# A change to a kernel

A Trainium2 kernel in Tile. Each change is traced through the code before it is run; then its result is given, and at the end why.

## The inputs

The reference program's inputs, by name, type and shape:

~~~text
x: float32 [16, 48, 48, 96]
L0_conv_in_proj_w: float32 [384, 96]
L0_conv_conv_w: float32 [3, 3, 1, 192]
L0_conv_conv_b: float32 [192]
L0_conv_x_proj_w: float32 [4, 38, 192]
L0_conv_dt_proj_w: float32 [4, 192, 6]
L0_conv_dt_proj_b: float32 [4, 192]
L0_conv_A_log: float32 [4, 192, 16]
L0_conv_Ds: float32 [4, 192]
L0_conv_out_proj_w: float32 [96, 192]
L0_conv_e1_w: float32 [384, 192]
L0_conv_e1_b: float32 [384]
L0_conv_bn1_g: float32 [384]
L0_conv_bn1_b: float32 [384]
L0_conv_bn1_m: float32 [384]
L0_conv_bn1_v: float32 [384]
L0_conv_e2_w: float32 [3, 3, 1, 384]
L0_conv_e2_b: float32 [384]
L0_conv_bn2_g: float32 [384]
L0_conv_bn2_b: float32 [384]
L0_conv_bn2_m: float32 [384]
L0_conv_bn2_v: float32 [384]
L0_conv_e3_w: float32 [96, 384]
L0_conv_e3_b: float32 [96]
L0_conv_se1_w: float32 [48, 96]
L0_conv_se1_b: float32 [48]
L0_conv_se2_w: float32 [96, 48]
L0_conv_se2_b: float32 [96]
L0_ffn_W1: float32 [384, 96]
L0_ffn_b1: float32 [384]
L0_ffn_W2: float32 [96, 384]
L0_ffn_b2: float32 [96]
L1_conv_in_proj_w: float32 [384, 96]
L1_conv_conv_w: float32 [192, 1, 3, 3]
L1_conv_conv_b: float32 [192]
L1_conv_x_proj_w: float32 [4, 38, 192]
L1_conv_dt_proj_w: float32 [4, 192, 6]
L1_conv_dt_proj_b: float32 [4, 192]
L1_conv_A_logs: float32 [768, 16]
L1_conv_Ds: float32 [768]
L1_conv_out_norm_g: float32 [192]
L1_conv_out_norm_b: float32 [192]
L1_conv_out_proj_w: float32 [96, 192]
L1_ffn_W1: float32 [384, 96]
L1_ffn_b1: float32 [384]
L1_ffn_W2: float32 [96, 384]
L1_ffn_b2: float32 [96]
~~~

## The kernel

This version passes the check below. Parts that the changes do not touch are left out, as marked.

~~~python
# ... lines 1 to 5 stand in the diff
from concourse import mybir
from concourse._compat import with_exitstack
# ... lines 8 to 14 stand in the diff
AX = mybir.AxisListType
NB = 16
HW = 48
L = HW * HW
DM = 96
DI = 192
NS = 16
DR = 6
NT = L // 128
HID = 384
PW = HW + 2
SUB = 384
CH = 2 * SUB
NCH = L // CH
ND = 32
NG = 4
GROUPS = NS // NG
STEPS = 2 * NCH * 12 * GROUPS
SHARE = (1, 0, 0, 0)
_P = np.arange(128)
KK = np.stack([np.zeros(128, int), (_P >= 64).astype(int), np.ones(128, int)])
DD = np.stack([_P, np.where(_P < 64, 128 + _P, _P), np.where(_P < 64, _P, 64 + _P)])
DB = 128 + _P % 64
class Pack:
    def __init__(self):
        self.at, self.n, self.parts = {}, 0, []
    def add(self, name, a):
        a = np.asarray(a)
        a = a.reshape(a.shape[0], -1)
        self.at[name] = (self.n, a.shape[1], a.shape[0])
        self.n += a.shape[1]
        self.parts.append(a)
    def array(self):
        out = np.zeros((128, self.n), np.float32)
        for (at, width, rows), a in zip(self.at.values(), self.parts):
            out[:rows, at : at + width] = a
        return out
def pack_scan(pk, t, in_proj_w, conv_w, conv_b, x_proj_w, dt_proj_w, dt_proj_b, a_log, ds, out_w):
# ... lines 53 to 55 left out
    pk.add(t + "wza", wt[:, DI : DI + 128])
    pk.add(t + "wzb", wt[:, DI + 128 :])
    pk.add(t + "cw", np.concatenate([conv_w[:128], conv_w[DB]], 1))
    pk.add(t + "cb", np.stack([conv_b[:128], conv_b[DB]], 1))
    wbc = np.zeros((128, 3, 4, NS, 2), np.float32)
    wdt = np.zeros((128, 3, 4, DR), np.float32)
    dtw = np.zeros((4, DR, 2, 3, 128), np.float32)
    vec = np.zeros((128, 2, 3), np.float32)
    dsv = np.zeros((128, 2, 3), np.float32)
    al = np.zeros((ND, NG, 2, 3, 4, GROUPS), np.float32)
    for pair in range(2):
        for j in range(3):
            k = 2 * pair + KK[j]
            rows = x_proj_w[k, :, DD[j]]
            for kk in range(2):
                on = KK[j] == kk
                wdt[on, j, 2 * pair + kk] = rows[on, :DR]
                wbc[on, j, 2 * pair + kk, :, 0] = rows[on, DR : DR + NS]
                wbc[on, j, 2 * pair + kk, :, 1] = rows[on, DR + NS :]
                dtw[2 * pair + kk, :, pair, j, on] = dt_proj_w[k, DD[j]][on]
            vec[:, pair, j] = dt_proj_b[k, DD[j]]
            dsv[:, pair, j] = ds[k, DD[j]]
            rates = a_log[k, DD[j]].reshape(4, ND, GROUPS, NG)
            al[:, :, pair, j] = rates.transpose(1, 3, 0, 2)
    pk.add(t + "wbc", wbc)
    pk.add(t + "wdt", wdt)
    pk.add(t + "dtw", dtw.reshape(4 * DR, -1))
    pk.add(t + "dtb", vec)
    pk.add(t + "ds", dsv)
# ... lines 85 to 89 left out
def folds():
    f = np.zeros((ND, NG, 4, 4, ND), np.float32)
    for i in range(4):
        for d in range(ND):
# ... lines 94 to 96 left out
    return ap.rearrange("p (q f) -> p q f", f=SUB)
def img(ap, w=HW):
    return ap.rearrange("p (h w) -> p h w", w=w)
def swapped(ap):
    return ap.rearrange("p (w h) -> p h w", h=HW)
NQ = L // SUB
PQ = SUB // HW
TQ = SUB // 128
class Net:
    def __init__(self, ctx, tc, wpack, at, b2, ffw):
        self.tc, self.nc = tc, tc.nc
        nc = self.nc
        pool = lambda name, **kw: ctx.enter_context(tc.tile_pool(name=name, **kw))
        self.const = pool("const", bufs=1)
        self.dram = pool("dram", bufs=1, space=bass.MemoryType.DRAM)
        self.small = pool("small", bufs=2)
# ... lines 113 to 120 stand in the diff
        self.w = self.const.tile([128, wpack.shape[1]], F32, name="wpack_sb")
        self.at = at
        half = wpack.shape[1] // 2
        nc.sync.dma_start(self.w[:, :half], wpack[:, :half])
        nc.scalar.dma_start(self.w[:, half:], wpack[:, half:])
        self.ident = self.const.tile([128, 128], F32, name="ident")
        make_identity(nc, self.ident)
        self.ones = self.const.tile([128, 128], F32, name="ones")
        nc.vector.memset(self.ones, 1.0)
        self.eps = {}
        for e in (1e-6, 1e-5):
            self.eps[e] = self.const.tile([128, 1], F32, name=f"eps{len(self.eps)}")
            nc.vector.memset(self.eps[e], e)
        self.a, self.skip = {}, {}
        for t in ("l0", "l1"):
            a = self.const.tile([128, 2 * 12 * GROUPS], F32, name=t + "_a")
            nc.scalar.activation(a, self.get(t + "al"), AF.Exp)
# ... lines 138 to 140 left out
            dv = self.get(t + "ds")
# ... lines 142 to 146 left out
        for t, bias in (("bn1", "e1b"), ("bn2", "e2b")):
            s = self.const.tile([128, 3], F32, name=t + "_s")
            nc.scalar.activation(s, self.get(t + "v"), AF.Sqrt, bias=self.eps[1e-5])
            nc.vector.reciprocal(s, s)
            nc.vector.tensor_tensor(s, s, self.get(t + "g"), ALU.mult)
            b = self.const.tile([128, 3], F32, name=t + "_b")
            nc.vector.tensor_tensor(b, self.get(bias), self.get(t + "m"), ALU.subtract)
            nc.vector.tensor_tensor(b, b, s, ALU.mult)
            nc.vector.tensor_tensor(b, b, self.get(t + "b"), ALU.add)
            self.bn[t] = (s, b)
        self.ow1 = {}
        for v, name in (("g", "ong"), ("b", "onb")):
            for i, half in enumerate("ab"):
                n = (128, 64)[i]
                o = self.const.tile([n, DM], F32, name=f"ow{half}{v}")
                nc.vector.tensor_scalar_mul(o, self.get("l1ow" + half), self.get(name)[:n, i : i + 1])
                self.ow1[v, half] = o
        self.ff = {}
        for i, t in enumerate(("l0", "l1")):
            st = self.bigt([128, HID + 3 * DM], "st")
            nc.sync.dma_start(st, ffw[:, i])
            w8 = self.const.tile([128, HID + 3 * DM], F8, name=t + "_w8")
            nc.vector.tensor_copy(w8, st, saturate=False)
            b8 = self.small.tile([128, 3], F8, name="b8")
            nc.vector.tensor_copy(b8, self.get(t + "b1"), saturate=False)
            b1 = self.const.tile([128, 3], F32, name=t + "_b1")
            nc.vector.tensor_copy(b1, b8)
            b2s = self.small.tile([128, DM], F32, name="b2s")
            nc.scalar.dma_start(b2s, b2[i : i + 1, :].broadcast_to([128, DM]))
            b28 = self.small.tile([128, DM], F8, name="b28")
            nc.vector.tensor_copy(b28, b2s, saturate=False)
            b2q = self.const.tile([128, DM], F16, name=t + "_b2")
            nc.vector.tensor_copy(b2q, b28)
            self.ff[t] = (w8, b1, b2q)
        self.taps = {}
        for name, w, at in (
# ... lines 183 to 189 left out
        ):
            dg = self.one.tile([128, 9, 128], F32, name="dg")
            for k in range(9):
                nc.vector.tensor_scalar_mul(dg[:, k, :], self.ident, self.get(w)[:, at + k : at + k + 1])
            d = self.dram.tile([128, 9 * 128], F32, name="taps_" + name)
            nc.sync.dma_start(d, dg.rearrange("p k m -> p (k m)"))
            self.taps[name] = d
        self.s = []
        for i in range(2):
            d = lambda name, shape: self.dram.tile(shape, F32, name=f"{name}_{i}")
            self.s.append(
                {
                    "x": d("x", [128, NT * DM]),
                    "xt": d("xt", [DM, L]),
                    "u": [d(f"u{j}", [128, L]) for j in range(3)],
                    "y": [d(f"y{j}", [128, L]) for j in range(3)],
                    "bc": d("bc", [4 * NS, NCH * 2 * CH]),
# ... lines 207 to 213 stand in the diff
    def bigt(self, shape, name, dt=F32):
# ... lines 215 to 252 stand in the diff
        p = self.bigt([128, PW * PW], name)
        nc.gpsimd.memset(p[:, : PW + 1], 0.0)
        sides = p[:, PW - 1 : PW - 1 + PW * (PW - 1)].rearrange("p (r w) -> p r w", w=PW)
        nc.gpsimd.memset(sides[:, :, 0:2], 0.0)
        nc.gpsimd.memset(p[:, PW * (PW - 1) :], 0.0)
# ... lines 258 to 268 stand in the diff
                nc.tensor.matmul(
                    img(o[:, :SUB]),
                    lhsT=dg[:, k, :],
                    rhs=img(p, PW)[:, PQ * q + i : PQ * q + i + PQ, j : j + HW],
# ... lines 273 to 315 stand in the diff
                    nc.scalar.activation(
                        swapped(u[2][64:])[:, PQ * q : PQ * q + PQ, :],
                        img(o[64:, :SUB]),
# ... lines 319 to 422 stand in the diff
                        lhsT=self.skip[t][:, j, :] if pair == 0 else self.ident,
                        rhs=first[:, q * SUB : (q + 1) * SUB],
# ... lines 425 to 492 stand in the diff
        s1, b1 = self.bn["bn1"]
# ... lines 494 to 547 stand in the diff
                for k, (y, w) in enumerate(terms):
                    nc.tensor.matmul(
                        o[:, i * DM : (i + 1) * DM],
                        lhsT=y[:, at : at + 128],
                        rhs=w,
# ... lines 553 to 558 stand in the diff
                nc.vector.tensor_tensor(xq, o[:, : TQ * DM], xq, ALU.add)
            else:
                for i in range(TQ):
                    at = TQ * q + i
                    nc.vector.scalar_tensor_tensor(
                        xq[:, i, :],
                        o[:, i * DM : (i + 1) * DM],
                        scale[:, at : at + 1],
                        xq[:, i, :],
# ... lines 568 to 590 stand in the diff
                nc.tensor.matmul(
                    o[:, i : i + 1],
                    lhsT=sq[:, i * 128 : (i + 1) * 128],
                    rhs=self.ones[: sq.shape[0], 0:1],
                    start=(k == 0),
# ... lines 596 to 603 stand in the diff
    def feed_forward(self, t, x):
        nc = self.nc
# ... lines 606 to 657 stand in the diff
        yield from self.before("l1", s, x)
    def final(self, i, out):
        nc, s = self.nc, self.s[i]
        ya, yb = yield from self.merge(s)
# ... lines 662 to 684 stand in the diff
    net = Net(ctx, tc, wpack, at, b2, ffw)
# ... lines 686 to 704 stand in the diff
        ("l0", i["L0_conv_conv_w"].reshape(9, DI).T, "A_log", "Ds"),
        ("l1", i["L1_conv_conv_w"].reshape(DI, 9), "A_logs", "Ds"),
    ):
        g = lambda n: i[f"L{t[1]}_conv_{n}"]
        pack_scan(
            pk,
            t,
            g("in_proj_w"),
            cw,
            g("conv_b"),
            g("x_proj_w"),
            g("dt_proj_w"),
            g("dt_proj_b"),
            g(al).reshape(4, DI, NS),
            g(ds).reshape(4, DI),
            g("out_proj_w"),
        )
        pk.add(t + "b1", cols(i[f"L{t[1]}_ffn_b1"]))
    g = lambda n: i[f"L0_conv_{n}"]
    for t in ("bn1", "bn2"):
        for v in "gbmv":
            pk.add(t + v, cols(g(f"{t}_{v}")))
    pk.add("e1b", cols(g("e1_b")))
    pk.add("e2b", cols(g("e2_b")))
    pk.add("e1a", g("e1_w").T[:128])
    pk.add("e1c", g("e1_w").T[128:])
    pk.add("e2w", g("e2_w").reshape(9, 3, 128).transpose(2, 1, 0))
    pk.add("e3w", g("e3_w").T.reshape(3, 128, DM).transpose(1, 0, 2))
# ... lines 733 to 741 left out
    for k in range(2):
        ffw[:DM, k, :HID] = i[f"L{k}_ffn_W1"].T
        ffw[:, k, HID:] = i[f"L{k}_ffn_W2"].T.reshape(3, 128, DM).transpose(1, 0, 2).reshape(128, 3 * DM)
    b2 = np.stack([i["L0_ffn_b2"], i["L1_ffn_b2"]])
    return pk, ffw, b2
def kernel(**inputs):
    import concourse.bacc as bacc
    from concourse.bass_utils import run_bass_kernel_spmd
    i = {k: np.asarray(v) for k, v in inputs.items()}
    pk, ffw, b2 = packed(i)
    x = np.ascontiguousarray(i["x"]).reshape(NB, L, DM)
    arrays = {
        "in_x_dram": x,
        "in_wpack_dram": pk.array(),
        "in_b2_dram": b2,
        "in_ffw_dram": ffw,
        "in_fold_dram": folds(),
    }
    nc = bacc.Bacc("TRN2", target_bir_lowering=False, num_devices=1)
    ap = {
        n: nc.dram_tensor(n, a.shape, mybir.dt.from_np(a.dtype), kind="ExternalInput").ap()
        for n, a in arrays.items()
    }
    out = nc.dram_tensor("out_0_dram", (NB, L, DM), F32, kind="ExternalOutput").ap()
    with tile.TileContext(nc) as tc:
        metaformer_kernel(
# ... lines 768 to 770 left out
            pk.at,
# ... lines 772 to 777 left out
    return r.results[0]["out_0_dram"].reshape(NB, HW, HW, DM)
~~~

## The check

Each version is built for the chip and then run in the instruction-level simulator with its race detector on. The run must end, and the outputs must be finite and agree with the reference within bounds. A version can fail by a data race, a semaphore race, a deadlock, NaN or inf, wrong values, a read of memory that it has not written, or a refusal by the build. The simulator fills memory that was never written with NaN and refuses most reads of bytes that still belong to an earlier tile. Tile gives a tile its slot at its first write; tiles of one tag take their slots in the order in which the code first writes them, while other ready work may be reordered; a deadlock over slots is found when the kernel is built. The race detector takes semaphore waits and drains, with what follows from them, as order. Queue order serves between TensorE's matmuls and transposes, except in the row-tile case below; on another engine it does not order a compute instruction's write after an earlier compute instruction's read, whatever the distance. It also counts as data races, when nothing orders them, two engines on one PSUM bank and 32-partition quadrant, reads included; two matmuls from different row tiles of one tiling mode into one bank and quadrant; and two Pool instructions in which different Q7 cores both read or both write the same 16 partitions, the cores being counted from each operand's start partition. A wait on an engine's compute instruction covers its earlier compute instructions. Most reads of SBUF or PSUM bytes last written under another tensor's name are refused, padding included.

## Change 1, to the kernel above

~~~diff
--- before.py
+++ after.py
@@ -1,5 +1,7 @@
+import collections
+import inspect
+import itertools
 from contextlib import ExitStack
-import ml_dtypes
 import numpy as np
 import concourse.bass as bass
 import concourse.tile as tile
@@ -8,7 +10,6 @@
 from concourse.masks import make_identity
 F32 = mybir.dt.float32
 F16 = mybir.dt.float16
-BF16 = mybir.dt.bfloat16
 F8 = mybir.dt.float8e5
 AF = mybir.ActivationFunctionType
 ALU = mybir.AluOpType
@@ -113,8 +114,7 @@
         self.sw = pool("sw", bufs=2)
         self.ps = pool("ps", bufs=2, space=bass.MemoryType.PSUM)
         self.psy = pool("psy", bufs=1, space=bass.MemoryType.PSUM)
-        self.xp = pool("xp", bufs=1)
-        self.big = pool("big", bufs=5)
+        self.big = pool("big", bufs=6)
         self.one = pool("one", bufs=1)
         self.work = pool("work", bufs=2)
         self.pq = pool("pq", bufs=2, space=bass.MemoryType.PSUM)
@@ -207,7 +207,6 @@
                     "dd": {(p, j): d(f"dd{p}{j}", [128, NCH * 2 * CH]) for p in range(2) for j in range(3)},
                 }
             )
-        self.turn = 0
     def get(self, name):
         at, width, rows = self.at[name]
         return self.w[:rows, at : at + width]
@@ -215,38 +214,81 @@
         return self.big.tile(shape, dt, name=name, tag="big")
     def pst(self, name="pst"):
         return self.pq.tile([128, 512], F32, name=name, tag="pq")
+    def piped(self, n, weight, *stages):
+        vals = [None] * n
+        for t in range(n + len(stages) - 1):
+            for k in reversed(range(len(stages))):
+                q = t - k
+                if 0 <= q < n:
+                    r = stages[k](q, vals[q])
+                    if inspect.isgenerator(r):
+                        r = yield from r
+                    vals[q] = r
+            yield weight if t < n else 1
+    def columns(self, weight, put, *terms):
+        nc = self.nc
+        def product(q, _):
+            o = self.pst()
+            for k, (w, y) in enumerate(terms):
+                nc.tensor.matmul(
+                    o[: w.shape[1], :SUB],
+                    lhsT=w,
+                    rhs=y[:, q * SUB : (q + 1) * SUB],
+                    start=(k == 0),
+                    stop=(k == len(terms) - 1),
+                )
+            return o
+        yield from self.piped(NQ, weight, product, put)
     def norm(self, x, eps):
         nc = self.nc
+        third = NT // 3
+        wide = [128, third, DM]
         m = self.small.tile([128, NT], F32, name="m")
         nc.vector.tensor_reduce(m, x, AX.X, ALU.add)
         nc.vector.tensor_scalar_mul(m, m, 1.0 / DM)
+        yield 3
         xm = self.bigt([128, NT, DM], "xm")
-        nc.gpsimd.tensor_tensor(xm, x, m.unsqueeze(2).broadcast_to([128, NT, DM]), ALU.subtract)
-        yield 6
+        for i in range(3):
+            at = slice(i * third, (i + 1) * third)
+            nc.gpsimd.tensor_tensor(
+                xm[:, at], x[:, at], m[:, at].unsqueeze(2).broadcast_to(wide), ALU.subtract
+            )
+            yield 2
+        yield 3
         sq = self.bigt([128, NT, DM], "sq")
         nc.scalar.activation(sq, xm, AF.Square)
+        yield 4
         s = self.small.tile([128, NT], F32, name="s")
         nc.vector.tensor_reduce(s, sq, AX.X, ALU.add)
-        yield 2
+        yield 3
         nc.scalar.activation(s, s, AF.Sqrt, bias=self.eps[eps], scale=1.0 / DM)
+        yield 5
         r = self.small.tile([128, NT], F32, name="r")
         nc.vector.reciprocal(r, s)
-        nc.gpsimd.tensor_tensor(xm, xm, r.unsqueeze(2).broadcast_to([128, NT, DM]), ALU.mult)
-        yield 4
+        yield 3
+        for i in range(3):
+            at = slice(i * third, (i + 1) * third)
+            nc.gpsimd.tensor_tensor(
+                xm[:, at], xm[:, at], r[:, at].unsqueeze(2).broadcast_to(wide), ALU.mult
+            )
+            yield 2
+        yield 3
         return xm
     def channels_first(self, xn, dt, name):
         nc = self.nc
         xt = self.bigt([DM, L], name, dt)
-        for q in range(NQ):
+        def turned(q, _):
             p = self.pst()
             for i in range(TQ):
                 nc.tensor.transpose(p[:DM, i * 128 : (i + 1) * 128], xn[:, TQ * q + i, :], self.ident)
+            return p
+        def put(q, p):
             out = xt[:, q * SUB : (q + 1) * SUB]
             if dt == F32:
                 nc.scalar.copy(out, p[:DM, :SUB])
             else:
                 nc.vector.tensor_copy(out, p[:DM, :SUB], saturate=False)
-            yield 1
+        yield from self.piped(NQ, 1.5, turned, put)
         return xt
     def padded(self, name):
         nc = self.nc
@@ -258,11 +300,13 @@
         return p
     def inside(self, p, q):
         return img(p, PW)[:, 1 + PQ * q : 1 + PQ + PQ * q, 1 : 1 + HW]
-    def conv(self, p, name, done):
-        nc = self.nc
+    def diagonals(self, name):
         dg = self.one.tile([128, 9, 128], F32, name="dg")
-        nc.sync.dma_start(dg.rearrange("p k m -> p (k m)"), self.taps[name])
-        for q in range(NQ):
+        self.nc.sync.dma_start(dg.rearrange("p k m -> p (k m)"), self.taps[name])
+        return dg
+    def conv(self, p, dg, put):
+        nc = self.nc
+        def nine(q, _):
             o = self.pst()
             for k in range(9):
                 i, j = divmod(k, 3)
@@ -273,43 +317,41 @@
                     start=(k == 0),
                     stop=(k == 8),
                 )
-            yield 6
-            done(q, o)
-            yield 0.8
+                if k in (1, 3, 5):
+                    yield 1.5
+            return o
+        yield from self.piped(NQ, 2, nine, put)
     def before(self, t, s, x):
         nc = self.nc
         xn = yield from self.norm(x, 1e-6)
         xt = yield from self.channels_first(xn, F32, "xt")
-        nc.scalar.dma_start(s["xt"], xt)
+        nc.sync.dma_start(s["xt"], xt)
         u = [None] * 3
         cb = self.get(t + "cb")
         for name, half in (("wxa", "a"), ("wxb", "b")):
+            dg = self.diagonals(t + half)
             p = self.padded(name)
-            for q in range(NQ):
-                o = self.pst()
-                nc.tensor.matmul(
-                    o[:, :SUB], lhsT=self.get(t + name), rhs=xt[:, q * SUB : (q + 1) * SUB], start=True, stop=True
-                )
+            def pixels(q, o):
                 nc.scalar.copy(self.inside(p, q), img(o[:, :SUB]))
-                yield 0.7
+            yield from self.columns(1.5, pixels, (self.get(t + name), xt))
             if half == "a":
                 u[0] = self.bigt([128, L], "u0")
-                def done(q, o):
+                def put(q, o):
                     nc.scalar.activation(
                         u[0][:, q * SUB : (q + 1) * SUB], o[:, :SUB], AF.Identity, bias=cb[:, 0:1]
                     )
-                yield from self.conv(p, t + half, done)
+                yield from self.conv(p, dg, put)
                 nc.scalar.activation(u[0], u[0], AF.Silu)
-                yield 1
+                yield 5
                 u[1] = self.bigt([128, L], "u1")
                 nc.scalar.copy(swapped(u[1][64:]), img(u[0][64:]))
-                yield 1
+                yield 3
                 u[2] = self.bigt([128, L], "u2")
                 nc.scalar.copy(swapped(u[2][:64]), img(u[0][:64]))
-                nc.scalar.dma_start(s["u"][0], u[0])
-                yield 1
+                nc.sync.dma_start(s["u"][0], u[0])
+                yield 3
             else:
-                def done(q, o):
+                def put(q, o):
                     nc.scalar.activation(
                         u[1][:64, q * SUB : (q + 1) * SUB], o[:64, :SUB], AF.Identity, bias=cb[:64, 1:2]
                     )
@@ -319,104 +361,116 @@
                         AF.Identity,
                         bias=cb[64:, 1:2],
                     )
-                yield from self.conv(p, t + half, done)
+                yield from self.conv(p, dg, put)
                 nc.scalar.activation(u[1][:64], u[1][:64], AF.Silu)
                 nc.scalar.activation(u[2][64:], u[2][64:], AF.Silu)
-                yield 1
+                yield 7
                 for j in (1, 2):
-                    nc.scalar.dma_start(s["u"][j], u[j])
+                    nc.sync.dma_start(s["u"][j], u[j])
         wbc = self.get(t + "wbc").rearrange("p (j m) -> p j m", j=3)
         wdt = self.get(t + "wdt").rearrange("p (j m) -> p j m", j=3)
         dts = self.bigt([4 * DR, L], "dts")
-        for c in range(NCH):
-            row = self.work.tile([128, CH], F32, name="row", tag="w3")
-            for q in range(2):
-                cs = slice(c * CH + q * SUB, c * CH + (q + 1) * SUB)
-                for w, m in ((wdt, 4 * DR), (wbc, 128)):
-                    o = self.pst()
-                    for j in range(3):
-                        nc.tensor.matmul(
-                            o[:m, :SUB], lhsT=w[:, j, :], rhs=u[j][:, cs], start=(j == 0), stop=(j == 2)
-                        )
-                    out = dts[:, cs] if m < 128 else row[:, q * SUB : (q + 1) * SUB]
-                    nc.scalar.copy(out, o[:m, :SUB])
-                    yield 2
-            to = s["bc"].rearrange("r (c w f) -> r c w f", c=NCH, w=2)[:, c]
-            nc.scalar.dma_start(to, row)
+        def put(q, o):
+            nc.scalar.copy(dts[:, q * SUB : (q + 1) * SUB], o[: 4 * DR, :SUB])
+        yield from self.columns(2, put, *((wdt[:, j, :], u[j]) for j in range(3)))
+        rows = {}
+        def put(q, o):
+            c, half = divmod(q, 2)
+            if half == 0:
+                rows[c] = self.work.tile([128, CH], F32, name="row", tag="w3")
+            nc.scalar.copy(rows[c][:, half * SUB : (half + 1) * SUB], o[:, :SUB])
+            if half == 1:
+                to = s["bc"].rearrange("r (c w f) -> r c w f", c=NCH, w=2)[:, c]
+                nc.sync.dma_start(to, rows[c])
+        yield from self.columns(2, put, *((wbc[:, j, :], u[j]) for j in range(3)))
         dtw = self.get(t + "dtw").rearrange("p (a m) -> p a m", m=128)
+        def inputs(pair, j, dl):
+            to = s["dd"][pair, j].rearrange("p (c w f) -> p c w f", c=NCH, w=2)
+            nc.sync.dma_start(to[:, :, 0, :], dl.rearrange("p (c f) -> p c f", c=NCH))
+            for c in range(NCH):
+                du = self.work.tile([128, CH], F32, name="du", tag="w3")
+                cs = slice(c * CH, (c + 1) * CH)
+                nc.gpsimd.tensor_tensor(du, dl[:, cs], u[j][:, cs], ALU.mult)
+                nc.sync.dma_start(to[:, c, 1, :], du)
+                yield 2
+        done = None
         for pair in range(2):
             for j in range(3):
                 col = 3 * pair + j
                 dl = self.bigt([128, L], "dl")
-                for q in range(NQ):
-                    o = self.pst()
-                    cs = slice(q * SUB, (q + 1) * SUB)
-                    nc.tensor.matmul(o[:, :SUB], lhsT=dtw[:, col, :], rhs=dts[:, cs], start=True, stop=True)
+                def put(q, o):
                     nc.scalar.activation(
-                        dl[:, cs], o[:, :SUB], AF.Identity, bias=self.get(t + "dtb")[:, col : col + 1]
+                        dl[:, q * SUB : (q + 1) * SUB],
+                        o[:, :SUB],
+                        AF.Identity,
+                        bias=self.get(t + "dtb")[:, col : col + 1],
                     )
-                    yield 0.7
+                yield from self.columns(1.5, put, (dtw[:, col, :], dts))
                 nc.scalar.activation(dl, dl, AF.Exp)
                 nc.scalar.activation(dl, dl, AF.Ln, bias=1.0)
-                to = s["dd"][pair, j].rearrange("p (c w f) -> p c w f", c=NCH, w=2)
-                nc.scalar.dma_start(to[:, :, 0, :], dl.rearrange("p (c f) -> p c f", c=NCH))
-                yield 1
-                for c in range(NCH):
-                    du = self.work.tile([128, CH], F32, name="du", tag="w3")
-                    cs = slice(c * CH, (c + 1) * CH)
-                    nc.gpsimd.tensor_tensor(du, dl[:, cs], u[j][:, cs], ALU.mult)
-                    nc.sync.dma_start(to[:, c, 1, :], du)
-                    yield 1.9
-    def scan(self, t, s):
-        nc = self.nc
-        rates = self.a[t].rearrange("p (a b i g) -> p a b i g", a=2, b=3, i=4)
+                yield 5
+                if done:
+                    yield from inputs(*done)
+                done = pair, j, dl
+        yield from inputs(*done)
+    def scans(self, phases):
+        nc, tc = self.nc, self.tc
         steps = []
-        for pair in range(2):
-            for c in range(NCH) if pair == 0 else reversed(range(NCH)):
-                for j in range(3):
-                    for i in range(4):
-                        for g in range(GROUPS):
-                            steps.append((pair, c, j, i, g))
-        held = {}
-        def loaded(pair, c, j, i, g):
-            if g == 0:
-                d = self.sw.tile([128, 2, CH], F32, name="d", bufs=4)
-                rows = s["dd"][pair, j][32 * i : 32 * i + 32, c * 2 * CH : (c + 1) * 2 * CH]
-                nc.sync.dma_start(
-                    d.rearrange("p w f -> p (w f)"), rows.unsqueeze(1).broadcast_to([ND, NG, 2 * CH])
-                )
-                held["d"] = d
-            kk = KK[j][32 * i]
-            if (j, i) in ((0, 0), (1, 2)):
-                b = self.sw.tile([128, 2, CH], F32, name="bc", bufs=6)
-                at = (2 * pair + kk) * NS + g * NG
-                rows = s["bc"][at : at + NG, c * 2 * CH : (c + 1) * 2 * CH]
-                nc.sync.dma_start(
-                    b.rearrange("p w f -> p (w f)"), rows.unsqueeze(0).broadcast_to([ND, NG, 2 * CH])
-                )
-                held["bc", g] = b
-            return held["d"], held["bc", g]
-        def begun(pair, c, j, i, g):
-            d, bc = loaded(pair, c, j, i, g)
+        for f, (t, s, _, _) in enumerate(phases):
+            for pair in range(2):
+                for c in range(NCH) if pair == 0 else reversed(range(NCH)):
+                    for j in range(3):
+                        for i in range(4):
+                            for g in range(GROUPS):
+                                steps.append((f, t, s, pair, c, j, i, g))
+        rates = {t: a.rearrange("p (a b i g) -> p a b i g", a=2, b=3, i=4) for t, a in self.a.items()}
+        todo = [work for _, _, work, _ in phases]
+        total = [w for _, _, _, w in phases]
+        given = [0.0] * len(phases)
+        ds, bcs, firsts, cur, pys = {}, {}, {}, {}, {}
+        folds = collections.deque()
+        kept = {"carry": None, "before": None}
+        def ready(f):
+            assert f == 0 or todo[f - 1] is None, "what a scan reads is not written yet"
+        def load_d(tile):
+            f, t, s, pair, c, j, i, g = steps[tile * GROUPS]
+            ready(f)
+            d = self.sw.tile([128, 2, CH], F32, name="d", bufs=4)
+            rows = s["dd"][pair, j][32 * i : 32 * i + 32, c * 2 * CH : (c + 1) * 2 * CH]
+            nc.sync.dma_start(d.rearrange("p w f -> p (w f)"), rows.unsqueeze(1).broadcast_to([ND, NG, 2 * CH]))
+            ds[tile] = d
+        def load_bc(block, g):
+            f, t, s, pair, c, j, i, _ = steps[block * 6 * GROUPS]
+            ready(f)
+            b = self.sw.tile([128, 2, CH], F32, name="bc", bufs=6)
+            at = (2 * pair + KK[j][32 * i]) * NS + g * NG
+            rows = s["bc"][at : at + NG, c * 2 * CH : (c + 1) * 2 * CH]
+            nc.sync.dma_start(b.rearrange("p w f -> p (w f)"), rows.unsqueeze(0).broadcast_to([ND, NG, 2 * CH]))
+            bcs[block, g] = b
+        def load_first(group):
+            f, t, s, pair, c, j, i, g = steps[group * 4 * GROUPS]
+            ready(f)
+            firsts[group] = self.sw.tile([128, CH], F32, name="first", bufs=1)
+            nc.sync.dma_start(firsts[group], s["u" if pair == 0 else "y"][j][:, c * CH : (c + 1) * CH])
+        def of(n):
+            return ds[n // GROUPS], bcs[n // (6 * GROUPS), n % GROUPS]
+        def decays(n):
+            f, t, s, pair, c, j, i, g = steps[n]
             a = self.ps.tile([128, 2, 512], F32, name="a", tag="ps").rearrange("p q f -> p (q f)")[:, :CH]
-            nc.scalar.activation(a, d[:, 0, :], AF.Exp, scale=rates[:, pair, j, i, g : g + 1])
+            nc.scalar.activation(a, of(n)[0][:, 0, :], AF.Exp, scale=rates[t][:, pair, j, i, g : g + 1])
+            cur["a", n] = a
+        def added(n):
+            d, bc = of(n)
             b = self.sw.tile([128, CH], F32, name="b", bufs=4)
             nc.gpsimd.tensor_tensor(b, d[:, 1, :], bc[:, 0, :], ALU.mult)
-            return a, b, bc[:, 1, :]
-        ready = [begun(*steps[0])]
-        before = carry = py = None
-        for n, (pair, c, j, i, g) in enumerate(steps):
-            if n + 1 < len(steps):
-                ready.append(begun(*steps[n + 1]))
-            a, b, cc = ready.pop(0)
-            cs = slice(c * CH, (c + 1) * CH)
-            if (j, i, g) == (0, 0, 0):
-                before = carry if c != (0, NCH - 1)[pair] else None
-                carry = self.sw.tile([128, 12 * GROUPS], F32, name="carry")
+            cur["b", n] = b
+        def folded(n, hc):
+            f, t, s, pair, c, j, i, g = steps[n]
+            group = n // (4 * GROUPS)
             if (i, g) == (0, 0):
                 py = self.psy.tile([128, 2, 512], F32, name="py")
-                first = self.sw.tile([128, CH], F32, name="first", bufs=1)
-                nc.sync.dma_start(first, s["u" if pair == 0 else "y"][j][:, cs])
+                pys[group] = py
+                first = firsts.pop(group)
                 for q in range(2):
                     nc.tensor.matmul(
                         py[:, q, :SUB],
@@ -425,68 +479,117 @@
                         start=True,
                         stop=False,
                     )
-            way = (lambda ap: ap) if pair == 0 else (lambda ap: ap[:, ::-1])
-            last = CH - 1 if pair == 0 else 0
-            at = (4 * j + i) * GROUPS + g
-            start = 0.0 if before is None else before[:, at : at + 1]
-            here = SHARE[self.turn % len(SHARE)] == 0
-            self.turn += 1
-            h = a if here else self.sw.tile([128, CH], F32, name="h")
-            nc.vector.tensor_tensor_scan(way(h), way(a), way(b), start, ALU.mult, ALU.add)
-            hc = self.sw.tile([128, CH], F32, name="hc", bufs=4)
-            (nc.vector if here else nc.gpsimd).tensor_tensor(hc, h, cc, ALU.mult)
-            if c != (NCH - 1, 0)[pair]:
-                nc.scalar.copy(carry[:, at : at + 1], h[:, last : last + 1])
+                if (group + 1) * 4 * GROUPS < len(steps):
+                    load_first(group + 1)
+            py = pys[group]
+            end = (i, g) == (3, GROUPS - 1)
             for q in range(2):
                 nc.tensor.matmul(
                     py[:, q, :SUB],
                     lhsT=self.fold[:, i, :],
                     rhs=hc[:, q * SUB : (q + 1) * SUB],
                     start=False,
-                    stop=((i, g) == (3, GROUPS - 1)),
+                    stop=end,
                 )
-            if (i, g) == (3, GROUPS - 1):
+            if end:
                 yt = self.sw.tile([128, CH], F32, name="yt", bufs=1)
                 nc.scalar.copy(sub(yt), py[:, :, :SUB])
-                nc.scalar.dma_start(s["y"][j][:, cs], yt)
-            yield
+                nc.sync.dma_start(s["y"][j][:, c * CH : (c + 1) * CH], yt)
+        def step(n):
+            f, t, s, pair, c, j, i, g = steps[n]
+            if (j, i, g) == (0, 0, 0):
+                kept["before"] = kept["carry"] if c != (0, NCH - 1)[pair] else None
+                kept["carry"] = self.sw.tile([128, 12 * GROUPS], F32, name="carry")
+            way = (lambda ap: ap) if pair == 0 else (lambda ap: ap[:, ::-1])
+            last = CH - 1 if pair == 0 else 0
+            at = (4 * j + i) * GROUPS + g
+            start = 0.0 if kept["before"] is None else kept["before"][:, at : at + 1]
+            a, b, cc = cur.pop(("a", n)), cur.pop(("b", n)), of(n)[1][:, 1, :]
+            here = SHARE[n % len(SHARE)] == 0
+            h = a if here else self.sw.tile([128, CH], F32, name="h")
+            nc.vector.tensor_tensor_scan(way(h), way(a), way(b), start, ALU.mult, ALU.add)
+            hc = self.sw.tile([128, CH], F32, name="hc", bufs=4)
+            def product():
+                (nc.vector if here else nc.gpsimd).tensor_tensor(hc, h, cc, ALU.mult)
+            if here:
+                product()
+                product = None
+            if c != (NCH - 1, 0)[pair]:
+                nc.scalar.copy(kept["carry"][:, at : at + 1], h[:, last : last + 1])
+            folds.append((n + (1 if here else 2), n, hc))
+            return product
+        blocks, tiles = len(steps) // (6 * GROUPS), len(steps) // GROUPS
+        bc_at = collections.defaultdict(list)
+        for block in range(blocks):
+            for g, slot in enumerate((-16, -16, -3, -2)):
+                bc_at[block * 6 * GROUPS + slot if block else -16].append((block, g))
+        load_first(0)
+        for n in range(-4 * GROUPS, len(steps) + 3):
+            for block, g in bc_at.get(n, ()):
+                load_bc(block, g)
+            if n % GROUPS == 0 and 0 <= n // GROUPS + 3 < tiles:
+                load_d(n // GROUPS + 3)
+            product = step(n) if 0 <= n < len(steps) else None
+            if 0 <= n + 2 < len(steps):
+                decays(n + 2)
+            if 0 <= n + 3 < len(steps):
+                added(n + 3)
+            if product:
+                product()
+            while folds and folds[0][0] <= n:
+                _, m, hc = folds.popleft()
+                folded(m, hc)
+            if 0 <= n < len(steps):
+                f = n // STEPS
+                share = (n % STEPS + 1) / (AHEAD * STEPS)
+                while todo[f] is not None and (given[f] < total[f] * share or share >= 1):
+                    w = next(todo[f], None)
+                    if w is None:
+                        todo[f] = None
+                    else:
+                        given[f] += w
     def merge(self, s):
         nc = self.nc
         y = []
         for j in range(3):
             y.append(self.bigt([128, L], f"y{j}"))
             nc.sync.dma_start(y[j], s["y"][j])
-        nc.gpsimd.tensor_tensor(img(y[0][:64]), img(y[0][:64]), swapped(y[2][:64]), ALU.add)
-        yield 5.5
-        nc.gpsimd.tensor_tensor(img(y[0][64:]), img(y[0][64:]), swapped(y[1][64:]), ALU.add)
-        yield 5.5
         low = self.bigt([64, L], "low")
         nc.scalar.copy(img(low), swapped(y[2][64:]))
-        yield 1
-        nc.gpsimd.tensor_tensor(y[1][:64], y[1][:64], low, ALU.add)
-        yield 5.5
+        yield 4
+        third = HW // 3
+        for into, of in ((img(y[0][:64]), swapped(y[2][:64])), (img(y[0][64:]), swapped(y[1][64:]))):
+            for i in range(3):
+                at = slice(i * third, (i + 1) * third)
+                nc.gpsimd.tensor_tensor(into[:, at], into[:, at], of[:, at], ALU.add)
+                yield 2
+        for c in range(NCH):
+            cs = slice(c * CH, (c + 1) * CH)
+            nc.gpsimd.tensor_tensor(y[1][:64, cs], y[1][:64, cs], low[:, cs], ALU.add)
+            yield 2
+        yield 3
         return y[0], y[1][:64]
     def gate(self, t, s, ya, yb):
         nc = self.nc
         xt = self.bigt([DM, L], "xt")
         nc.sync.dma_start(xt, s["xt"])
+        yield 4
         z = []
         for name, n in (("wza", 128), ("wzb", 64)):
-            z.append(self.bigt([n, L], name))
-            for q in range(NQ):
-                cs = slice(q * SUB, (q + 1) * SUB)
-                o = self.pst()
-                nc.tensor.matmul(o[:n, :SUB], lhsT=self.get(t + name), rhs=xt[:, cs], start=True, stop=True)
-                nc.scalar.copy(z[-1][:, cs], o[:n, :SUB])
-                yield 0.7
+            zi = self.bigt([n, L], name)
+            z.append(zi)
+            def put(q, o):
+                nc.scalar.copy(zi[:, q * SUB : (q + 1) * SUB], o[:n, :SUB])
+            yield from self.columns(1.5, put, (self.get(t + name), xt))
         for zi in z:
             nc.scalar.activation(zi, zi, AF.Silu)
-        yield 1
+        yield 8
         for zi, y in zip(z, (ya, yb)):
             for c in range(NCH):
                 cs = slice(c * CH, (c + 1) * CH)
                 nc.gpsimd.tensor_tensor(y[:, cs], y[:, cs], zi[:, cs], ALU.mult)
-                yield 1.9
+                yield 2
+        yield 3
         return z
     def branch(self, ya, yb):
         nc = self.nc
@@ -494,54 +597,54 @@
         s2, b2 = self.bn["bn2"]
         t2 = self.bigt([DM, L], "t2")
         for m in range(3):
+            dg = self.diagonals(f"e{m}")
             p = self.padded("e1")
-            for q in range(NQ):
-                cs = slice(q * SUB, (q + 1) * SUB)
-                o = self.pst()
-                for i, (name, y) in enumerate((("e1a", ya), ("e1c", yb))):
-                    nc.tensor.matmul(
-                        o[:, :SUB],
-                        lhsT=self.get(name)[:, m * 128 : (m + 1) * 128],
-                        rhs=y[:, cs],
-                        start=(i == 0),
-                        stop=(i == 1),
-                    )
+            def pixels(q, o):
                 nc.scalar.activation(
                     self.inside(p, q), img(o[:, :SUB]), AF.Relu, bias=b1[:, m : m + 1], scale=s1[:, m : m + 1]
                 )
-                yield 1.4
-            def done(q, o):
+            ms = slice(m * 128, (m + 1) * 128)
+            yield from self.columns(2, pixels, (self.get("e1a")[:, ms], ya), (self.get("e1c")[:, ms], yb))
+            full = self.bigt([128, L], "tm")
+            def put(q, o):
+                nc.scalar.activation(
+                    full[:, q * SUB : (q + 1) * SUB],
+                    o[:, :SUB],
+                    AF.Relu,
+                    bias=b2[:, m : m + 1],
+                    scale=s2[:, m : m + 1],
+                )
+            yield from self.conv(p, dg, put)
+            def put(q, o):
                 cs = slice(q * SUB, (q + 1) * SUB)
-                tm = self.work.tile([128, SUB], F32, name="tm", tag="w1")
-                nc.scalar.activation(tm, o[:, :SUB], AF.Relu, bias=b2[:, m : m + 1], scale=s2[:, m : m + 1])
-                o = self.pst()
-                nc.tensor.matmul(
-                    o[:DM, :SUB], lhsT=self.get("e3w")[:, m * DM : (m + 1) * DM], rhs=tm, start=True, stop=True
-                )
                 if m == 0:
                     nc.scalar.activation(t2[:, cs], o[:DM, :SUB], AF.Identity, bias=self.get("e3b"))
                 else:
                     nc.vector.tensor_tensor(t2[:, cs], o[:DM, :SUB], t2[:, cs], ALU.add)
-            yield from self.conv(p, f"e{m}", done)
+            yield from self.columns(1.5, put, (self.get("e3w")[:, m * DM : (m + 1) * DM], full))
         mean = self.small.tile([DM, 1], F32, name="mean")
         nc.vector.tensor_reduce(mean, t2, AX.X, ALU.add)
         nc.vector.tensor_scalar_mul(mean, mean, 1.0 / L)
+        yield 4
         o = self.pst()
         nc.tensor.matmul(o[:48, :1], lhsT=self.get("se1w"), rhs=mean, start=True, stop=True)
+        yield 3
         s48 = self.small.tile([48, 1], F32, name="s48")
         nc.scalar.activation(s48, o[:48, :1], AF.Relu, bias=self.get("se1b"))
-        yield 2.4
+        yield 3
         o = self.pst()
         nc.tensor.matmul(o[:DM, :1], lhsT=self.get("se2w"), rhs=s48, start=True, stop=True)
+        yield 3
         s96 = self.small.tile([DM, 1], F32, name="s96")
         nc.scalar.activation(s96, o[:DM, :1], AF.Sigmoid, bias=self.get("se2b"))
+        yield 4
         dg = self.small.tile([DM, DM], F32, name="dg96")
         nc.vector.tensor_scalar_mul(dg, self.ident[:DM, :DM], s96)
-        yield 1
+        yield 3
         return t2, dg
     def add_out(self, x, terms, scale=None):
         nc = self.nc
-        for q in range(NQ):
+        def product(q, _):
             o = self.pst()
             for i in range(TQ):
                 at = (TQ * q + i) * 128
@@ -553,6 +656,10 @@
                         start=(k == 0),
                         stop=(k == len(terms) - 1),
                     )
+                if i < TQ - 1:
+                    yield len(terms) / 2
+            return o
+        def put(q, o):
             xq = x[:, TQ * q : TQ * (q + 1), :]
             if scale is None:
                 xq = xq.rearrange("p s c -> p (s c)")
@@ -568,23 +675,32 @@
                         ALU.mult,
                         ALU.add,
                     )
-            yield TQ * len(terms) / 2
+        yield from self.piped(NQ, len(terms) / 2, product, put)
     def centred(self, ya, yb):
         nc = self.nc
         both = (ya, yb)
         squares = [self.bigt([y.shape[0], L], "sq") for y in both]
-        for q in range(NQ):
+        def put(q, o):
             cs = slice(q * SUB, (q + 1) * SUB)
+            for y in both:
+                n = y.shape[0]
+                nc.vector.scalar_tensor_tensor(y[:, cs], o[:n, :SUB], -1.0 / DI, y[:, cs], ALU.mult, ALU.add)
+            return cs
+        def square(q, cs):
+            for y, sq in zip(both, squares):
+                nc.scalar.activation(sq[:, cs], y[:, cs], AF.Square)
+        def total(q, _):
             o = self.pst()
             for i, y in enumerate(both):
                 nc.tensor.matmul(
-                    o[:, :SUB], lhsT=self.ones[: y.shape[0], :], rhs=y[:, cs], start=(i == 0), stop=(i == 1)
+                    o[:, :SUB],
+                    lhsT=self.ones[: y.shape[0], :],
+                    rhs=y[:, q * SUB : (q + 1) * SUB],
+                    start=(i == 0),
+                    stop=(i == 1),
                 )
-            for y, sq in zip(both, squares):
-                n = y.shape[0]
-                nc.vector.scalar_tensor_tensor(y[:, cs], o[:n, :SUB], -1.0 / DI, y[:, cs], ALU.mult, ALU.add)
-                nc.scalar.activation(sq[:, cs], y[:, cs], AF.Square)
-            yield 2.4
+            return o
+        yield from self.piped(NQ, 2.5, total, put, square)
         o = self.pst()
         for i in range(NT):
             for k, sq in enumerate(squares):
@@ -596,8 +712,10 @@
                     stop=(k == 1),
                 )
             yield 0.8
+        yield 2
         r = self.small.tile([128, NT], F32, name="rt")
         nc.scalar.activation(r, o[:, :NT], AF.Sqrt, bias=self.eps[1e-5], scale=1.0 / DI)
+        yield 5
         nc.vector.reciprocal(r, r)
         yield 1
         return r
@@ -606,52 +724,69 @@
         w8, b1, b2 = self.ff[t]
         xn = yield from self.norm(x, 1e-5)
         xq = yield from self.channels_first(xn, F8, "xq")
-        for q in range(NQ):
-            h1 = self.work.tile([128, 3, SUB], F16, name="h1", tag="w3")
-            for m in range(3):
-                o = self.pst()
-                nc.tensor.matmul(
-                    o[:, :SUB],
-                    lhsT=w8[:DM, m * 128 : (m + 1) * 128],
-                    rhs=xq[:, q * SUB : (q + 1) * SUB],
-                    start=True,
-                    stop=True,
-                )
-                nc.scalar.copy(h1[:, m, :], o[:, :SUB])
-                yield 0.7
-                nc.vector.tensor_scalar(h1[:, m, :], h1[:, m, :], b1[:, m : m + 1], 0.0, ALU.add, ALU.max)
-            hq = self.work.tile([128, 3, SUB], F8, name="hq", tag="w1")
-            nc.vector.tensor_copy(hq, h1, saturate=False)
-            yield 0.7
+        hq = self.bigt([128, 3, L], "hq", F8)
+        h1 = {}
+        def hidden(n, _):
+            q, m = divmod(n, 3)
+            o = self.pst()
+            nc.tensor.matmul(
+                o[:, :SUB],
+                lhsT=w8[:DM, m * 128 : (m + 1) * 128],
+                rhs=xq[:, q * SUB : (q + 1) * SUB],
+                start=True,
+                stop=True,
+            )
+            return o
+        def rounded(n, o):
+            q, m = divmod(n, 3)
+            if m == 0:
+                h1[q] = self.work.tile([128, 3, SUB], F16, name="h1", tag="w3")
+            nc.scalar.copy(h1[q][:, m, :], o[:, :SUB])
+        def relu(n, _):
+            q, m = divmod(n, 3)
+            h = h1[q][:, m, :]
+            nc.vector.tensor_scalar(h, h, b1[:, m : m + 1], 0.0, ALU.add, ALU.max)
+            if m == 2:
+                nc.vector.tensor_copy(hq[:, :, q * SUB : (q + 1) * SUB], h1[q], saturate=False)
+        yield from self.piped(3 * NQ, 1.5, hidden, rounded, relu)
+        def product(q, _):
             o = self.pst()
             for i in range(TQ):
+                at = (TQ * q + i) * 128
                 for m in range(3):
                     nc.tensor.matmul(
                         o[:, i * DM : (i + 1) * DM],
-                        lhsT=hq[:, m, i * 128 : (i + 1) * 128],
+                        lhsT=hq[:, m, at : at + 128],
                         rhs=w8[:, HID + m * DM : HID + (m + 1) * DM],
                         start=(m == 0),
                         stop=(m == 2),
                     )
+            return o
+        def half(q, o):
             y1 = self.work.tile([128, TQ, DM], F16, name="y1")
             nc.scalar.copy(y1.rearrange("p s c -> p (s c)"), o[:, : TQ * DM])
-            yield 0.5
+            return y1
+        def add(q, y1):
             nc.gpsimd.tensor_tensor(y1, y1, b2.unsqueeze(1).broadcast_to([128, TQ, DM]), ALU.add)
             xs = x[:, TQ * q : TQ * (q + 1), :]
             nc.gpsimd.tensor_tensor(xs, xs, y1, ALU.add)
-            yield 1.5
+        yield from self.piped(NQ, 2, product, half, add)
+        yield 2
     def tokens(self, src):
-        x = self.xp.tile([128, NT, DM], F32, name="xs")
+        x = self.bigt([128, NT, DM], "xs")
         self.nc.sync.dma_start(x, src)
         return x
     def first(self, i, src):
-        yield from self.before("l0", self.s[i], self.tokens(src))
+        x = self.tokens(src)
+        yield 4
+        yield from self.before("l0", self.s[i], x)
     def middle(self, i, src):
         nc, s = self.nc, self.s[i]
         ya, yb = yield from self.merge(s)
         yield from self.gate("l0", s, ya, yb)
         t2, dg = yield from self.branch(ya, yb)
         x = self.tokens(src)
+        yield 4
         yield from self.add_out(x, [(ya, self.get("l0owa")), (yb, self.get("l0owb")), (t2, dg)])
         yield from self.feed_forward("l0", x)
         nc.sync.dma_start(s["x"], x.rearrange("p s c -> p (s c)"))
@@ -662,23 +797,13 @@
         r = yield from self.centred(ya, yb)
         za, zb = yield from self.gate("l1", s, ya, yb)
         x = self.tokens(s["x"].rearrange("p (s c) -> p s c", c=DM))
+        yield 4
         yield from self.add_out(x, [(ya, self.ow1["g", "a"]), (yb, self.ow1["g", "b"])], r)
         yield from self.add_out(x, [(za, self.ow1["b", "a"]), (zb, self.ow1["b", "b"])])
         yield from self.feed_forward("l1", x)
         nc.sync.dma_start(out, x)
-WORK = {"first": 201, "middle": 464, "final": 151}
-AHEAD = 0.94
-def together(scan, others):
-    total = sum(WORK[name] for name, _ in others)
-    def all_others():
-        for _, gen in others:
-            yield from gen
-    other, done = all_others(), 0
-    for n, _ in enumerate(scan):
-        while done < total * (n + 1) / (AHEAD * STEPS):
-            done += next(other, 1e9)
-    for _ in other:
-        pass
+WORK = {"first": 320, "middle": 720, "final": 244}
+AHEAD = 268 / 288
 @with_exitstack
 def metaformer_kernel(ctx: ExitStack, tc: tile.TileContext, x, wpack, at, b2, ffw, fold, out):
     nc = tc.nc
@@ -686,19 +811,24 @@
     net.fold = net.const.tile([128, 4, 128], F32, name="fold_sb")
     nc.scalar.dma_start(net.fold.rearrange("p a b -> p (a b)"), fold)
     image = lambda ap, m: ap[m].rearrange("(s p) c -> p s c", p=128)
-    first = lambda m: ("first", net.first(m % 2, image(x, m)))
-    middle = lambda m: ("middle", net.middle(m % 2, image(x, m)))
-    final = lambda m: ("final", net.final(m % 2, image(out, m)))
-    scan = lambda t, m: net.scan(t, net.s[m % 2])
-    for _ in first(0)[1]:
-        pass
+    first = lambda m: (net.first(m % 2, image(x, m)), WORK["first"])
+    middle = lambda m: (net.middle(m % 2, image(x, m)), WORK["middle"])
+    final = lambda m: (net.final(m % 2, image(out, m)), WORK["final"])
+    phases = []
+    def phase(t, m, *work):
+        gens = [g for g, _ in work]
+        phases.append((t, net.s[m % 2], itertools.chain(*gens), sum(w for _, w in work)))
     for m in range(0, NB, 2):
-        together(scan("l0", m), [final(m - 1), first(m + 1)] if m else [first(m + 1)])
-        together(scan("l0", m + 1), [middle(m)])
-        together(scan("l1", m), [middle(m + 1)])
-        together(scan("l1", m + 1), [final(m), first(m + 2)] if m + 2 < NB else [final(m)])
-    for _ in final(NB - 1)[1]:
-        pass
+        phase("l0", m, *([final(m - 1)] if m else []), first(m + 1))
+        phase("l0", m + 1, middle(m))
+        phase("l1", m, middle(m + 1))
+        phase("l1", m + 1, final(m), *([first(m + 2)] if m + 2 < NB else []))
+    with tc.manual_schedule():
+        for _ in first(0)[0]:
+            pass
+        net.scans(phases)
+        for _ in final(NB - 1)[0]:
+            pass
 def packed(i):
     pk = Pack()
     for t, cw, al, ds in (
~~~

### Trace

1. The diff, hunk by hunk.
- Imports change; `BF16` goes.
- Pool `xp` goes; `big` goes from 5 to 6 slots.
- `self.turn` goes.
- New `piped` and `columns` (tag `pq`, 2 slots); `norm` splits its Pool work in thirds; `channels_first` is piped.
- `diagonals` loads `dg` (pool `one`, 1 slot); `conv` is piped.
- `before`: stores move to `nc.sync`; `inputs` runs one `dl` late.
- `scan` becomes `scans`: prefetch of `d` (4 slots), `bc` (6), `first` (1), `a` (`ps`, 2), `b` (4), `hc` (4); folds deferred.
- `merge`, `gate`: reordered and split.
- `branch`: new big tile `full`.
- `add_out`, `centred`, `feed_forward` piped; `hq` becomes a big tile.
- `tokens` takes tag `big`.
- New `WORK`, `AHEAD`, `phases`, and `tc.manual_schedule()`.

2. Space. SBUF gains one 10000-byte `big` slot (PW·PW·4) and loses `xp` (9216) and tag `w1` (two slots of 1536). `hq` is 6912 bytes and `full` 9216, both under the slot. PSUM pools are unchanged: 4+2+2 = 8 banks.

3. Do six `big` slots suffice? A slot frees after the tile's last reader.
- `before`: at `u2` the live tiles are `xt`, `p`, u0, u1, u2 at most; half b adds the new `p` while the old `p` is finished: 5. The `dl` stage holds u0..u2, `dts`, the `done` dl and the new dl: 6. A third dl is first written after `inputs` of the first, so 6 is the peak. `x` dies inside `norm`.
- `merge`: 4. `gate`: ya, yb, `xt`, two z: 5.
- `branch`: ya, yb, `p`, `full`, `t2`: 5.
- `final`: ya, yb, za, zb, `x`: 5; `feed_forward`: `x`, `xm`, `sq`, then `xq`, `hq`.
The `work` generators are chained, so only one runs at a time. The count fits.

4. `piped` on `pq`. Stages run `reversed`, so at tick t `put(t-1)` is issued before `product(t)`: two tiles at most. In three-stage uses only the middle stage reads `o`. `h1` tag `w3`: at t=3 `relu(1)`, `rounded(2)`; t=4 `relu(2)` finishes h1[0], then `rounded(3)` opens h1[1]. Closures use `m`, `col`, `dl`, `zi` only inside their own `yield from`. `inputs(*done)` carries its values explicitly.

5. `ready(f)`. STEPS = 2·3·12·4 = 288. `share` reaches 1 when n%288+1 ≥ 268, i.e. n = 267 if `AHEAD * STEPS` rounds to 268, n = 268 otherwise; the while loop then drains `todo[f]`. The earliest loads of the next phase: `load_bc` at 288−16 = 272, `load_d` at tile 72, n = 276, `load_first(18)` at fold of step 272. All follow 268, so the assert holds.

6. `d`, 4 slots. Tile k loads at n = 4(k−3). Tile k−4 was last read by `decays(4k−13)` at n = 4k−15 and `added` at 4k−16, both earlier. First use: `added(0)` at n = −3, tile 0 loaded at −12.

7. `bc`, 6 slots. Block = 24 steps. Block B g0, g1 load at 24B−16: 4 old plus 2 = 6. g2 loads at 24B−3 and needs old g0, last used at step 24B−4. That step has n%4 = 0, `SHARE[0]` = 1, `here` false; its `product()` is still issued in iteration 24B−4. g3 loads at 24B−2; old g1 is used at step 24B−3 by DVE. First reads: `added(24B+2)` at 24B−1, after the load. `steps[block*24]` gives (j,i) = (0,0) or (1,2), as before.

8. `a`, 2 PSUM slots, and `carry`. In iteration n `step(n)` reads a[n] (scan, DVE product, ScalarE carry copy) before `decays(n+2)` writes that slot; a[n+1] holds the other. The carry copy and the DVE product both read a[n] from two engines. The Trainium skill, PSUM — Partial Sum Buffer, counts read against read on one bank and quadrant as a collision; Tile serializes same-bank pairs within one tensor, and that tracking is per access. `b`: b[n+3] is written after step n, with n+1, n+2 live: fits 4.

9. Fold order. Steps 0..3 queue dues 2, 2, 3, 4, in FIFO order. Iteration 2 pops 0 and 1; 3 pops 2; 4 pops 3; step 4 is due 6. `hc` live at most 3; `product` of step 0 precedes its fold. `py` (1 slot): group end step 15 folds at n = 16 with the `yt` copy; step 16 folds at 18 with `start=True`. The last step 4607·… of a phase, 287, folds at 288; the loop runs to len+2.

10. `first` against `y` stores. `load_first(group+1)` is issued at the first fold of `group`, after the matmuls reading the single slot. Pair 1 starts at group 9 = (c 2, j 0), reading y[0] chunk 2 stored by group 6; loaded at the start of group 8, after group 6 ended. Group 10 reads y[1] c2 (group 7), loaded at start of 9. Group 11 reads y[2] c2 (group 8), loaded at start of 10. All stores precede.

11. Does the next phase's work read `y` before the scan's last store? Phase f's last step is 287 (j = 2, c = 0, pair 1), due 288. In iteration n = 288 the folds loop runs `folded(287)` and issues the store to `s["y"][2]` before the work loop with f+1 begins `merge`, which loads y. Check which s: phase 1 runs `middle(m)`, reading y of phase 0. The `while folds` block sits above `if 0 <= n < len(steps)`, so the store is traced first and Tile draws the DRAM dependency. For the last phase `final(NB-1)` follows `scans`.

12. Overwrites across phases. Phase 1's `middle(m)` rewrites s[0] u, bc, dd after scan 0 finished; phase 1 scans s[1]. Phase 3 runs `final(m)` then `first(m+2)` on s[0]; the prefetch for phase 4 follows the drain at 268. Phase 4's `final(m-1)` reads y of s[1], stored by iteration 288 as in step 11.

13. Operands. Pool splits keep equal start partitions: `img(y[0][64:])` with `swapped(y[1][64:])`, `y[1][:64]` with `low`. `low` reads y[2][64:], untouched by the adds to y[0]. `hq[:, :, q*SUB…]` is fully written over q = 0..5 before `product` reads it. `dg` reload waits for the former conv's matmuls, issued earlier. `t2` at m = 0 is written before the adds.

14. `tc.manual_schedule()`: the Trainium skill does not say what it does; by steps 3 to 12 every slot is freed by earlier-traced instructions, so program order cannot cycle, including on the single `nc.sync` queue.

15. No printed line shows a fault. The riskiest new access is `merge`'s load of `s["y"][2]` at n = 288, closed by the fold loop standing above the work loop; next is the six-slot peak at `dl`. Residual risk lies in `manual_schedule` at build. A pass is forecast.

Verdict before the run: it passes the check (chance of passing: 70 in 100).

### Result

The version passed the check.

## Why change 1 passed

A near version failed with a data race:

~~~text
PsumBankConflict: PSUM bank conflict (core 0): Activation READ(a_809) and the earlier DVE READ(a_809) both use PSUM bank 3, partitions 0-31, and nothing orders them: the earlier instruction is DVE instruction #107 and engine Activation is only synchronized with DVE instructions through #106.
Prior Instruction I-830 : DVE TensorTensor wait:S[DVE_49]>=106 out=[dt.float32@hc_829_set:[[768, 128], [1, 768]]] in=[dt.float32@a_809_set:[[1024, 128], [1, 768]], dt.float32@bc_791_set+768:[[1536, 128], [1, 768]]] op=AluOpType.mult  update:S[DVE_49]++1
[cut]
~~~

From that version to this one:

~~~diff
--- before.py
+++ after.py
@@ -509,15 +509,12 @@
             h = a if here else self.sw.tile([128, CH], F32, name="h")
             nc.vector.tensor_tensor_scan(way(h), way(a), way(b), start, ALU.mult, ALU.add)
-            carried = None
-            if c != (NCH - 1, 0)[pair]:
-                carried = nc.scalar.copy(kept["carry"][:, at : at + 1], h[:, last : last + 1])
             hc = self.sw.tile([128, CH], F32, name="hc", bufs=4)
             def product():
-                return (nc.vector if here else nc.gpsimd).tensor_tensor(hc, h, cc, ALU.mult)
+                (nc.vector if here else nc.gpsimd).tensor_tensor(hc, h, cc, ALU.mult)
             if here:
-                p = product()
-                if carried is not None:
-                    tc.declare_no_dep(p.ins, carried.ins, reason="both read h")
+                product()
                 product = None
+            if c != (NCH - 1, 0)[pair]:
+                nc.scalar.copy(kept["carry"][:, at : at + 1], h[:, last : last + 1])
             folds.append((n + (1 if here else 2), n, hc))
             return product
~~~

The riskiest place is the PSUM tile `a` in `step(n)` when `here` is true, which is three steps in four since `SHARE = (1, 0, 0, 0)`. Then `h = a`, and two engines read it: VectorE in `tensor_tensor(hc, h, cc, ALU.mult)` and ScalarE in `nc.scalar.copy(kept["carry"][:, at : at + 1], h[:, last : last + 1])`.

The rule comes from the Trainium skill, PSUM — Partial Sum Buffer: two engines on one bank and 32-partition quadrant collide, read against read included, with an error status and wrong data. The check counts the same pair as a race.

This version traces `product()` first and the carry copy after it, and removes no dependency. Tile then orders the same-bank pair within one tensor, and the pass shows the order survives under `tc.manual_schedule()`. The kernel before the change used the same order with no exemption.

The near version added `tc.declare_no_dep(p.ins, carried.ins, reason="both read h")`. Its message names DVE TensorTensor I-830, writing `hc_829` and reading `a_809`, against an Activation READ of `a_809` on bank 3, partitions 0-31. Activation was synchronized only through DVE #106, likely the scan, and not the product #107. The Activation instruction is cut from the message; the carry copy is the only ScalarE read of `a` in the printed code. The near version also traced the copy before the product; no run of that order without the exemption is shown.

On a chip. No chip run of this version is shown, and a pass in the simulator leaves that open.

The trace in hindsight. Step 8 decided it: it named the carry copy and the VectorE product as two engines reading a[n], and closed the pair by Tile's same-bank ordering. Step 15 ranked `merge`'s load of y as riskiest and left this pair out.

Step 9 is false at "The last step 4607·… of a phase": a phase's last step is 287, and the last of all 32 phases is 9215. Step 2 is false at "`xp` (9216)": its tile `[128, NT, DM]` in F32 is 18·96·4 = 6912 bytes per partition.

Step 14 rested on a guess about `tc.manual_schedule()`; the pass settles that build doubt and the six-slot peak of step 3.

To carry over. When a change reorders readers of a PSUM tile, list each pair of different engines on one bank and quadrant, reads included, and check that no `declare_no_dep` removes the order between them.
